# A change to a kernel

A Trainium2 kernel in Tile for eight cores. Each change is traced through the code before it is run; then its result is given, and at the end why.

## The inputs

From the reference program:

~~~python
kernel_name = 'mk_seq_postln_d1_jaxref_r4_7eecaf'
~~~

The reference program's inputs, by name, type and shape, before any split over the cores:

~~~text
L0_attn_x: bfloat16 [16, 512, 256]
L0_attn_qkv_w: bfloat16 [256, 768]
L0_attn_qkv_b: bfloat16 [768]
L0_attn_rq_w: bfloat16 [256, 64]
L0_attn_rq_b: bfloat16 [64]
L0_attn_rkv_w: bfloat16 [256, 128]
L0_attn_rkv_b: bfloat16 [128]
L0_attn_rout_w: bfloat16 [64, 256]
L0_attn_rout_b: bfloat16 [256]
L0_attn_out_w: bfloat16 [256, 256]
L0_attn_out_b: bfloat16 [256]
L0_attn_gl_w: bfloat16 [16, 1]
L0_attn_gr_w: bfloat16 [16, 1]
L0_ffn_w_up: bfloat16 [1024, 256]
L0_ffn_w_down: bfloat16 [256, 1024]
~~~

## The kernel

This version passes the check below.

~~~python
import numpy as np
import ml_dtypes
from concourse import bass, mybir
from concourse.libnrt import ArmIdentity, get_dma_mask_from_physical
from concourse.kernels.custom_comms.operand import DstId, remote_transfer
BF = mybir.dt.bfloat16
F32 = mybir.dt.float32
ACTF = mybir.ActivationFunctionType
OP = mybir.AluOpType
AX = mybir.AxisListType
ENG = mybir.EngineType
FORCE = False
PIECES = [(0, 0, 256), (0, 256, 256)] + [(1, 128 * m, 128) for m in range(4)]
def input_shard_spec():
    return {"L0_attn_x": (("core_a", "core_b", "hbm"), None, None)}
def _consts():
    bf = ml_dtypes.bfloat16
    p = np.arange(128)
    a = p[:, None]
    r = p[None, :]
    c = {}
    c["ident"] = np.eye(128)
    c["pool"] = (a // 8 == np.arange(16)[None, :])
    c["own"] = a < r
    prev = (a >= r) & ~((a == 0) & (r == 0))
    c["prev"] = prev
    c["blk"] = (a // 16 == r // 16)
    tok = np.arange(512)[None, :]
    c["lm"] = ((a % 64) < tok // 8)
    NEG = -1e30
    first = np.concatenate([np.zeros((128, 128), bool), (a < r).T], axis=1)
    rest = np.concatenate([prev.T, (a < r).T], axis=1)
    c["rm"] = np.where(np.concatenate([first, rest, rest, rest], axis=1), 0.0, NEG)
    lr = [np.tile(np.arange(64)[None, :] < (128 * n + a) // 8, (1, 2)) for n in range(4)]
    c["lrm"] = np.where(np.concatenate(lr, axis=1), 0.0, NEG)
    off, arrs, o = {}, [], 0
    for k, v in c.items():
        off[k] = (o, o + v.shape[1])
        o += v.shape[1]
        arrs.append(v.astype(np.float32))
    bfarr = np.concatenate(arrs, axis=1).astype(bf)
    km = (a // 16 == np.arange(8)[None, :]).astype(np.float32)
    sm = np.zeros((128, 4, 20), np.float32)
    sm[0, 0, :16] = 1
    sm[:8, 0, 16:] = 1
    sm = sm.reshape(128, 80)
    misc = np.zeros((128, 8), np.float32)
    misc[:, 0] = -0.5
    misc[:, 1] = 0.5
    misc[:, 2] = 1e-5
    misc[:, 3] = -16.0
    fparr = np.concatenate([km, sm, 1.0 - sm, misc, np.ones((128, 128))], axis=1).astype(np.float32)
    return bfarr, off, fparr
def _target(arm):
    base = arm.logical - arm.logical % 8
    for k in range(8):
        a = ArmIdentity(int(arm) // 8 * 8 + k, n=128)
        if a.logical == base:
            return a
    raise AssertionError
def _arrivals(arm):
    n = 0
    for k in range(8):
        a = int(arm) // 8 * 8 + k
        if a != int(arm):
            n += bin(get_dma_mask_from_physical(a, int(arm))).count("1")
    return n
def _bcast(ap, n, pos):
    l = [list(e) for e in ap.ap]
    l.insert(pos, [0, n])
    return bass.AP(ap.tensor, ap.offset, l)
def kernel(tc, ins, outs):
    nc = tc.nc
    x = ins["L0_attn_x"]
    out = outs[0]
    bfarr, off, fparr = _consts()
    cb_d = nc.inline_tensor(bfarr, name="cbf")
    cf_d = nc.inline_tensor(fparr, name="cfp")
    V, S, G, T = nc.vector, nc.scalar, nc.gpsimd, nc.tensor
    from contextlib import ExitStack
    with ExitStack() as es:
        cpool = es.enter_context(tc.sbuf_pool(name="cst", bufs=1))
        wk = es.enter_context(tc.sbuf_pool(name="wk", bufs=2))
        psS = es.enter_context(tc.psum_pool(name="psS", bufs=2))
        psA = es.enter_context(tc.psum_pool(name="psA", bufs=1))
        psG = es.enter_context(tc.psum_pool(name="psG", bufs=3))
        dpool = es.enter_context(tc.tile_pool(name="land", bufs=1, space=bass.MemoryType.DRAM))
        land = [dpool.tile([8, PIECES[i][2], 256], BF, name=f"ld{i}") for i in range(6)]
        ov = out.rearrange("(r b) s d -> b r s d", b=2)
        def ct(shape, dt, name):
            return cpool.tile(shape, dt, name=name)
        xt = ct([128, 2, 4, 256], BF, "xt")
        cb = ct([128, bfarr.shape[1]], BF, "cb")
        cf = ct([128, fparr.shape[1]], F32, "cf")
        wqkv = ct([128, 2, 768], BF, "wqkv")
        wl = ct([128, 2, 320], BF, "wl")
        brow = ct([8, 128], BF, "brow")
        bvr = ct([128, 320], BF, "bvr")
        wo = ct([128, 2, 256], BF, "wo")
        wr = ct([128, 256], BF, "wr")
        obr = ct([128, 256], BF, "obr")
        wun = ct([128, 2048], BF, "wun")
        wdn = ct([128, 2048], BF, "wdn")
        def W(k, v):
            return cb[:, off[k][0]:off[k][1]]
        zz = ct([128, 640], BF, "zz")
        V.memset(zz[:].bitcast(F32), 0.0)
        V.memset(brow[:], 0.0)
        nc.sync.dma_start(out=xt[:, 0], in_=x[0].rearrange("(m p) d -> p m d", p=128))
        e = off["prev"][0]
        nc.scalar.dma_start(out=cb[:, 0:e], in_=cb_d[:, 0:e])
        wq_v = ins["L0_attn_qkv_w"][:, :].rearrange("(k p) f -> p k f", p=128)
        nc.scalar.dma_start(out=wqkv[:, :, 256:512], in_=wq_v[:, :, 256:512])
        wrm = ct([128, 2], BF, "wrm")
        S.activation(out=wrm[:, 0:1], in_=zz[:, 0:1], func=ACTF.Exp)
        wps = psA.tile([128, 512], F32, name="wps", tag="A")
        for i in range(24):
            T.matmul(wps[:, 0:128], lhsT=zz[:, 0:128], rhs=zz[:, 128:256], start=True, stop=True)
        nc.sync.dma_start(out=brow[0:4, :], in_=ins["L0_attn_qkv_b"][0:512].rearrange("(c p) -> c p", p=128))
        nc.sync.dma_start(out=wqkv[:, :, 0:256], in_=wq_v[:, :, 0:256])
        nc.sync.dma_start(out=cf[:, 0:176], in_=cf_d[:, 0:176])
        nc.sync.dma_start(out=brow[4:5, 0:64], in_=ins["L0_attn_rq_b"][:].unsqueeze(0))
        nc.sync.dma_start(out=brow[5:6, 0:64], in_=ins["L0_attn_rkv_b"][0:64].unsqueeze(0))
        nc.sync.dma_start(out=wqkv[:, :, 512:768], in_=wq_v[:, :, 512:768])
        nc.sync.dma_start(out=bvr[:, 0:256], in_=ins["L0_attn_qkv_b"][512:768].partition_broadcast(128))
        nc.sync.dma_start(out=bvr[:, 256:320], in_=ins["L0_attn_rkv_b"][64:128].partition_broadcast(128))
        rkv_v = ins["L0_attn_rkv_w"][:, :].rearrange("(k p) f -> p k f", p=128)
        G.memset(wl[:, :, 64:256].rearrange("p k (a c) -> p k a c", a=3)[:, :, 0:3:2, :], 0.0)
        nc.gpsimd.dma_start(out=wl[:, :, 0:64], in_=ins["L0_attn_rq_w"][:, :].rearrange("(k p) f -> p k f", p=128))
        nc.gpsimd.dma_start(out=wl[:, :, 128:192], in_=rkv_v[:, :, 0:64])
        nc.gpsimd.dma_start(out=wl[:, :, 256:320], in_=rkv_v[:, :, 64:128])
        nc.sync.dma_start(out=xt[:, 1], in_=x[1].rearrange("(m p) d -> p m d", p=128))
        nc.sync.dma_start(out=wun[:].rearrange("p (t d) -> p t d", t=8), in_=ins["L0_ffn_w_up"][:, :].rearrange("(t p) d -> p t d", p=128))
        nc.sync.dma_start(out=cf[:, 176:], in_=cf_d[:, 176:])
        nc.sync.dma_start(out=wdn[:].rearrange("p (t d) -> p t d", t=2), in_=ins["L0_ffn_w_down"][:, :].rearrange("(t p) d -> p t d", p=128))
        grow = ct([2, 128], BF, "grow")
        for i, nm in ((0, "L0_attn_gl_w"), (1, "L0_attn_gr_w")):
            nc.sync.dma_start(out=grow[i:i + 1, :].rearrange("o (j e) -> o j e", e=16),
                              in_=_bcast(ins[nm][:, :].rearrange("e o -> o e"), 8, 1))
        nc.sync.dma_start(out=wo[:], in_=ins["L0_attn_out_w"][:, :].rearrange("(k p) f -> p k f", p=128))
        nc.sync.dma_start(out=cb[:, e:], in_=cb_d[:, e:])
        ident = W("ident", 0)
        own_m = W("own", 0)
        poolm = W("pool", 0)
        blk = W("blk", 0)
        lm = W("lm", 0)
        km_mask = cf[:, 0:8]
        smask = cf[:, 8:88].rearrange("p (m h) -> p m h", m=4)
        nsmask = cf[:, 88:168].rearrange("p (m h) -> p m h", m=4)
        misc = cf[:, 168:176]
        ones_f = cf[:, 176:304]
        xT = [ct([128, 2, 512], BF, f"xT{b}") for b in range(2)]
        plT = [ct([128, 2, 128], BF, f"plT{b}") for b in range(2)]
        qT = [ct([128, 2, 512], BF, f"qT{b}") for b in range(2)]
        kT = [ct([128, 2, 512], BF, f"kT{b}") for b in range(2)]
        kmk = [[ct([128, 8, 640], BF, f"kmk{b}{t}") for t in range(2)] for b in range(2)]
        vF = [ct([128, 5, 272], BF, f"vF{b}") for b in range(2)]
        rqT = ct([128, 2, 512], BF, "rqT")
        rkT = ct([128, 2, 64], BF, "rkT")
        rkb = ct([128, 2, 2, 128], BF, "rkb")
        rvb = ct([128, 2, 2, 34], BF, "rvb")
        dens = ct([128, 8, 20], F32, "dens")
        lo = ct([128, 8, 384], BF, "lo")
        lT = [ct([128, 3, 512], BF, f"lT{b}") for b in range(2)]
        uT = [ct([128, 2, 512], BF, f"uT{b}") for b in range(2)]
        bc = ct([128, 8], F32, "bc")
        for t in range(2):
            V.tensor_copy(out=kmk[0][t][:, :, 0:128], in_=_bcast(zz[:, 0:128], 8, 1))
        V.tensor_copy(out=kmk[1][0][:], in_=_bcast(zz[:], 8, 1))
        G.memset(rvb[:], 0.0)
        for jj in range(2):
            G.memset(rvb[64 * jj:64 * jj + 64, :, :, 17 * jj + 16:17 * jj + 17], 1.0)
        for b in range(2):
            G.memset(vF[b][:, 1:5, :].rearrange("p m (h e) -> p (m h) e", e=17)[:, :, 16:17], 1.0)
        G.memset(kmk[1][1][:].bitcast(F32), 0.0)
        for b in range(2):
            G.memset(vF[b][:, 0, :], 0.0)
        G.memset(lo[:, :, 320:384], 0.0)
        G.memset(lo[:, :, 320:321], 1.0)
        G.memset(wr[:], 0.0)
        G.memset(obr[:], 0.0)
        nc.sync.dma_start(out=wr[0:64, :], in_=ins["L0_attn_rout_w"][:, :])
        nc.sync.dma_start(out=wr[64:65, :], in_=ins["L0_attn_rout_b"][:].unsqueeze(0))
        nc.sync.dma_start(out=obr[64:65, :], in_=ins["L0_attn_out_b"][:].unsqueeze(0))
        def kmk_dma(b, t, q):
            for j in range(8):
                q[j % len(q)].dma_start(out=kmk[b][t][16 * j:16 * j + 16, j, 128:640], in_=kT[b][16 * j:16 * j + 16, t, :])
        def front(b):
            for k in range(2):
                px = psG.tile([128, 512], BF, name="px", tag="G")
                for m in range(4):
                    T.transpose(px[:, 128 * m:128 * m + 128], xt[:, b, m, 128 * k:128 * k + 128], ident)
                V.tensor_copy(out=xT[b][:, k, :], in_=px[:])
                if b == 1:
                    yield
            if b == 0:
                pb = psG.tile([128, 8], BF, name="pbc", tag="G")
                T.transpose(pb[:], brow[:], ident[0:8, 0:8])
                V.tensor_copy(out=bc[:, 0:6], in_=pb[:, 0:6])
            for t in range(2):
                pk = psG.tile([128, 512], F32, name="pk", tag="G")
                for k in range(2):
                    T.matmul(pk[:], lhsT=wqkv[:, k, 256 + 128 * t:384 + 128 * t], rhs=xT[b][:, k, :], start=k == 0, stop=k == 1)
                if b == 0 and t == 0:
                    S.activation(out=kT[b][:, t, :], in_=pk[:], func=ACTF.Identity, bias=bc[:, 2 + t:3 + t], scale=1.0)
                else:
                    V.tensor_scalar(out=kT[b][:, t, :], in0=pk[:], scalar1=bc[:, 2 + t:3 + t], scalar2=None, op0=OP.add)
                    if b == 1:
                        kmk_dma(b, t, [nc.sync])
                if b == 1:
                    yield
                pq = psG.tile([128, 512], F32, name="pq", tag="G")
                for k in range(2):
                    T.matmul(pq[:], lhsT=wqkv[:, k, 128 * t:128 * t + 128], rhs=xT[b][:, k, :], start=k == 0, stop=k == 1)
                if b == 0:
                    V.tensor_scalar(out=qT[b][:, t, :], in0=pq[:], scalar1=bc[:, t:t + 1], scalar2=None, op0=OP.add)
                    for j in (0, 5, 1, 6, 2, 7, 3, 4):
                        if j >= 5:
                            S.activation(out=kmk[b][t][:, j, 128:640], in_=kT[b][:, t, :], func=ACTF.Copy, scale=km_mask[:, j:j + 1])
                        else:
                            V.tensor_scalar(out=kmk[b][t][:, j, 128:640], in0=kT[b][:, t, :], scalar1=km_mask[:, j:j + 1], scalar2=None, op0=OP.mult)
                else:
                    V.tensor_scalar(out=qT[b][:, t, :], in0=pq[:], scalar1=bc[:, t:t + 1], scalar2=None, op0=OP.add)
                yield
            for m in range(4):
                pv = psG.tile([128, 256], F32, name="pv", tag="G")
                for k in range(2):
                    T.matmul(pv[:], lhsT=xT[b][:, k, 128 * m:128 * m + 128], rhs=wqkv[:, k, 512:768], start=k == 0, stop=k == 1)
                vv = vF[b][:, 1 + m, :].rearrange("p (h e) -> p h e", e=17)[:, :, 0:16]
                V.tensor_tensor(out=vv, in0=pv[:].rearrange("p (h e) -> p h e", e=16), in1=bvr[:, 0:256].rearrange("p (h e) -> p h e", e=16), op=OP.add)
                if m % 2:
                    yield
            pp = psG.tile([128, 2, 64], F32, name="pp", tag="G")
            for k in range(2):
                for m in range(4):
                    T.matmul(pp[:, k, 16 * m:16 * m + 16], lhsT=xt[:, b, m, 128 * k:128 * k + 128], rhs=poolm, start=True, stop=True)
            V.tensor_copy(out=plT[b][:, :, :].rearrange("p k (d l) -> p k d l", d=2), in_=_bcast(pp[:], 2, 2))
            pr = psG.tile([128, 512], F32, name="pr", tag="G")
            for k in range(2):
                T.matmul(pr[:], lhsT=wl[:, k, 0:128], rhs=xT[b][:, k, :], start=k == 0, stop=k == 1)
            V.tensor_scalar(out=rqT[:, b, :], in0=pr[:], scalar1=bc[:, 4:5], scalar2=None, op0=OP.add)
            yield
            prk = psG.tile([128, 128], F32, name="prk", tag="G")
            for k in range(2):
                T.matmul(prk[:, 0:64], lhsT=wl[:, k, 128:256], rhs=plT[b][:, k, 0:64], start=k == 0, stop=k == 1)
            for k in range(2):
                T.matmul(prk[:, 64:128], lhsT=plT[b][:, k, :], rhs=wl[:, k, 256:320], start=k == 0, stop=k == 1)
            V.tensor_scalar(out=rkT[:, b, :], in0=prk[:, 0:64], scalar1=0.125, scalar2=bc[:, 5:6], op0=OP.mult, op1=OP.add)
            for j in range(4):
                V.tensor_scalar(out=rkb[:, b, j // 2, 64 * (j % 2):64 * (j % 2) + 64], in0=rkT[:, b, :], scalar1=km_mask[:, j:j + 1], scalar2=None, op0=OP.mult)
            for jj in range(2):
                V.scalar_tensor_tensor(
                    out=rvb[64 * jj:64 * jj + 64, b, :, 17 * jj:17 * jj + 16],
                    in0=prk[64 * jj:64 * jj + 64, 64:128].rearrange("p (g j e) -> p g j e", j=2, e=16)[:, :, jj, :], scalar=0.125,
                    in1=bvr[64 * jj:64 * jj + 64, 256:320].rearrange("p (g j e) -> p g j e", j=2, e=16)[:, :, jj, :],
                    op0=OP.mult, op1=OP.add)
            yield
        def lat_scores(b):
            pls = []
            for p in range(2):
                pz = psG.tile([128, 512], F32, name="pz", tag="G")
                T.matmul(pz[:], lhsT=rkb[:, b, p, :], rhs=rqT[:, b, :], start=True, stop=True)
                pl = wk.tile([128, 512], BF, name=f"pl{p}")
                S.activation(out=pl[:], in_=pz[:], func=ACTF.Exp, scale=0.25)
                V.tensor_tensor(out=pl[:], in0=pl[:], in1=lm, op=OP.mult)
                pls.append(pl)
            return pls
        def scores(b, n, t, prev):
            ps = psS.tile([128, 1024], F32, name="ps", tag="S")
            c = 128 * n + (0 if prev else 128)
            for j in range(8):
                T.matmul(ps[:, 128 * j:128 * j + 128], lhsT=kmk[b][t][:, j, c:c + 128], rhs=qT[b][:, t, 128 * n:128 * n + 128], start=True, stop=True)
            pt = wk.tile([128, 1024], BF, name="pt", bufs=6)
            S.activation(out=pt[:], in_=ps[:], func=ACTF.Exp, bias=misc[:, 3:4], scale=0.25)
            pm = pt[:].rearrange("p (h r) -> p h r", h=8)
            if not prev and t == 1 and n in (0, 2, 3):
                G.affine_select(out=pm, in_=pm, pattern=[[0, 8], [1, 128]], base=-1, channel_multiplier=-1, compare_op=OP.is_ge, fill=0.0)
            elif prev:
                G.affine_select(out=pm, in_=pm, pattern=[[0, 8], [-128, 128]], base=-1, channel_multiplier=129, compare_op=OP.is_ge, fill=0.0)
            else:
                V.tensor_tensor(out=pm, in0=pm, in1=_bcast(own_m, 8, 1), op=OP.mult)
            return pt
        def av(b, n, t, tiles, pa):
            for j in range(8):
                h = 8 * t + j
                o = pa[:, 17 * h:17 * h + 17]
                if n > 0:
                    T.matmul(o, lhsT=tiles[1][:, 128 * j:128 * j + 128], rhs=vF[b][:, n, 17 * h:17 * h + 17], start=True, stop=False)
                T.matmul(o, lhsT=tiles[0][:, 128 * j:128 * j + 128], rhs=vF[b][:, 1 + n, 17 * h:17 * h + 17], start=n == 0, stop=True)
        def finish_block(b, n, pls, pa):
            for p in range(2):
                T.matmul(pa[:, 272 + 34 * p:306 + 34 * p], lhsT=pls[p][:, 128 * n:128 * n + 128], rhs=rvb[:, b, p, :], start=True, stop=True)
            hp = tc.high_priority(400)
            hp.__enter__()
            pav = pa[:, 0:340].rearrange("p (h e) -> p h e", e=17)
            dn = dens[:, 4 * b + n, :]
            V.tensor_tensor(out=dn, in0=pav[:, :, 16], in1=smask[:, n, :], op=OP.add)
            rc = wk.tile([128, 20], F32, name="rc")
            V.reciprocal(out=rc[:], in_=dn)
            V.tensor_tensor(out=lo[:, 4 * b + n, 0:320].rearrange("p (h e) -> p h e", e=16), in0=pav[:, :, 0:16], in1=_bcast(rc[:], 16, 2), op=OP.mult)
            hp.__exit__(None, None, None)
        def attention(b):
            pls = []
            pend = []
            pas = {}
            def flush():
                n, t, tiles = pend.pop(0)
                if t == 0:
                    pas[n] = psA.tile([128, 512], F32, name="pa", tag="A")
                av(b, n, t, tiles, pas[n])
                if t == 1:
                    finish_block(b, n, pls, pas[n])
            for n in range(4):
                for t in range(2):
                    if (n, t) == (1, 0):
                        pls.extend(lat_scores(b))
                    tiles = [scores(b, n, t, False)]
                    if n > 0:
                        tiles.append(scores(b, n, t, True))
                    pend.append((n, t, tiles))
                    if len(pend) > 2:
                        flush()
                    yield
            flush()
            flush()
            yield
        def flag(bs):
            w = 80 * len(bs)
            d = dens[:, 4 * bs[0]:4 * bs[0] + 4 * len(bs), :].rearrange("p m h -> p (m h)")
            hp = tc.high_priority(400)
            hp.__enter__()
            c1 = wk.tile([128, 160], BF, name="c1")
            V.tensor_scalar(out=c1[:, 0:w], in0=d, scalar1=1e-30, scalar2=None, op0=OP.is_ge)
            c2 = wk.tile([128, 160], BF, name="c2")
            V.scalar_tensor_tensor(out=c2[:, 0:w], in0=d, scalar=1e30, in1=c1[:, 0:w], op0=OP.is_le, op1=OP.mult)
            hp.__exit__(None, None, None)
            return c2, w
        def load_flag(c2, w):
            pf = psA.tile([1, 160], F32, name="pf", tag="A")
            T.matmul(pf[:, 0:w], lhsT=ones_b[:], rhs=c2[:, 0:w], start=True, stop=True)
            fi = wk.tile([1, 1], mybir.dt.int32, name="fi")
            with nc.allow_low_precision("exact count"):
                V.tensor_reduce(out=fi[:], in_=pf[:, 0:w], axis=AX.X, op=OP.add)
            return nc.values_load(fi[0:1, 0:1], min_val=0, max_val=128 * w), 128 * w
        def safe_attention(b):
            rm = W("rm", 0).rearrange("p (n c) -> p n c", n=4)
            lrm = W("lrm", 0).rearrange("p (n c) -> p n c", n=4)
            with tc.For_i(0, 4, 1) as n:
                q0 = bass.ds(n * 128, 128)
                pa = psG.tile([128, 512], F32, name="spa", tag="G")
                for u in range(10):
                    lat = u >= 8
                    t, jp = u // 4, u % 4
                    w = 64 if lat else 256
                    ps = psG.tile([128, 2, w], F32, name="sps", tag="G")
                    if lat:
                        T.matmul(ps[:].rearrange("p a c -> p (a c)"), lhsT=rqT[:, b, q0], rhs=rkb[:, b, u - 8, :], start=True, stop=True)
                        madd = lrm[:, bass.ds(n, 1), :].rearrange("p o (a c) -> p (o a) c", a=2)
                    else:
                        for i in range(2):
                            T.matmul(ps[:, i, :], lhsT=qT[b][:, t, q0], rhs=kmk[b][t][:, 2 * jp + i, bass.ds(n * 128, 256)], start=True, stop=True)
                        madd = _bcast(rm[:, bass.ds(n, 1), :].rearrange("p o c -> p (o c)"), 2, 1)
                    sm = wk.tile([128, 2, w], F32, name=f"sm{w}", bufs=1)
                    V.scalar_tensor_tensor(out=sm[:], in0=ps[:], scalar=0.25, in1=madd, op0=OP.mult, op1=OP.add)
                    mx = wk.tile([128, 2], F32, name="mx", bufs=1)
                    V.tensor_reduce(out=mx[:], in_=sm[:], axis=AX.X, op=OP.max)
                    V.tensor_scalar(out=mx[:], in0=mx[:], scalar1=-1.0, scalar2=None, op0=OP.mult)
                    sp = wk.tile([128, 2, w], BF, name=f"sp{w}", bufs=1)
                    for i in range(2):
                        S.activation(out=sp[:, i, :], in_=sm[:, i, :], func=ACTF.Exp, bias=mx[:, i:i + 1], scale=1.0)
                    nt = w // 64
                    pt = psG.tile([128, 4, 128], BF, name="spt", tag="G")
                    flat = sp[:].rearrange("p a c -> p (a c)")
                    nt = w * 2 // 128
                    for i in range(nt):
                        T.transpose(pt[:, i, :], flat[:, 128 * i:128 * i + 128], ident)
                    st = wk.tile([128, 4, 128], BF, name="sst", bufs=1)
                    V.tensor_copy(out=st[:, 0:nt, :], in_=pt[:, 0:nt, :])
                    if lat:
                        p = u - 8
                        T.matmul(pa[:, 272 + 34 * p:306 + 34 * p], lhsT=st[:, 0, :], rhs=rvb[:, b, p, :], start=True, stop=True)
                    else:
                        for i in range(2):
                            h = 8 * t + 2 * jp + i
                            for k in range(2):
                                T.matmul(pa[:, 17 * h:17 * h + 17], lhsT=st[:, 2 * i + k, :],
                                         rhs=vF[b][:, bass.ds(n + k, 1), 17 * h:17 * h + 17].rearrange("p o e -> p (o e)"), start=k == 0, stop=k == 1)
                pav = pa[:, 0:340].rearrange("p (h e) -> p h e", e=17)
                rc = wk.tile([128, 20], F32, name="src", bufs=1)
                V.reciprocal(out=rc[:], in_=pav[:, :, 16])
                V.tensor_tensor(out=rc[:], in0=rc[:], in1=nsmask[:, bass.ds(n, 1), :].rearrange("p o h -> p (o h)"), op=OP.mult)
                V.tensor_tensor(out=lo[:, bass.ds(n + 4 * b, 1), 0:320].rearrange("p o (h e) -> p (o h) e", e=16), in0=pav[:, :, 0:16], in1=_bcast(rc[:], 16, 2), op=OP.mult)
        def guard(bs, flagged, after=ACTF.Exp):
            r, full = load_flag(*flagged)
            with tc.If(r < (1000000 if FORCE else full), preferred_fallthrough_block=False):
                for b in bs:
                    safe_attention(b)
                if after != ACTF.Exp:
                    S.activation(out=wrm[:, 1:2], in_=zz[:, 0:1], func=after)
        glb = ct([128, 128], BF, "glb")
        grb = ct([128, 128], BF, "grb")
        rwT = ct([128, 2, 128], BF, "rwT")
        RG = ct([128, 256], BF, "RG")
        RW = ct([128, 256], BF, "RW")
        nwr = ct([128, 256], BF, "nwr")
        woh = ct([128, 2, 256], BF, "woh")
        ones_b = ct([128, 1], BF, "onesb")
        V.memset(ones_b[:], 1.0)
        def gate_weights():
            pt_ = psG.tile([128, 260], BF, name="prt", tag="G")
            for t in range(2):
                T.transpose(pt_[:, 128 * t:128 * t + 128], wr[:, 128 * t:128 * t + 128], ident)
            T.transpose(pt_[:, 256:258], grow[:], ident[0:2, 0:2])
            V.tensor_copy(out=rwT[:], in_=pt_[:, 0:256].rearrange("p (t c) -> p t c", t=2))
            V.tensor_copy(out=bc[:, 6:8], in_=pt_[:, 256:258])
            V.tensor_scalar(out=grb[:], in0=blk, scalar1=bc[:, 7:8], scalar2=None, op0=OP.mult)
            V.tensor_scalar(out=glb[:], in0=blk, scalar1=bc[:, 6:7], scalar2=None, op0=OP.mult)
            V.tensor_scalar(out=woh[:], in0=wo[:], scalar1=0.5, scalar2=None, op0=OP.mult)
            V.tensor_scalar(out=nwr[:], in0=wr[:], scalar1=-1.0, scalar2=None, op0=OP.mult)
            yield
            pg = psG.tile([128, 512], F32, name="pg", tag="G")
            for t in range(2):
                T.matmul(pg[:, 128 * t:128 * t + 128], lhsT=rwT[:, t, :], rhs=grb[:], start=True, stop=True)
            V.tensor_copy(out=RG[:], in_=pg[:, 0:256])
            for t in range(2):
                T.matmul(pg[:, 256:512], lhsT=rwT[:, t, :], rhs=wo[:, t, :], start=t == 0, stop=t == 1)
            V.tensor_tensor(out=RW[:], in0=pg[:, 256:512], in1=obr[:], op=OP.add)
            yield
        wuT = ct([128, 2, 1024], BF, "wuT")
        wdT = ct([128, 8, 256], BF, "wdT")
        def ternary(src, which):
            sc = wk.tile([128, 2048], BF, name=f"sc{which}", bufs=1)
            ab = wk.tile([128, 1], F32, name="ab")
            S.activation(out=sc[:], in_=src[:], func=ACTF.Abs, accum_out=ab[:])
            yield
            pb = psG.tile([128, 1], F32, name="pb", tag="G")
            T.matmul(pb[:], lhsT=ones_f, rhs=ab[:], start=True, stop=True)
            th = wk.tile([128, 2], F32, name="th")
            V.tensor_scalar(out=th[:, 0:1], in0=pb[:], scalar1=0.5 / 262144.0, scalar2=None, op0=OP.mult)
            V.tensor_scalar(out=th[:, 1:2], in0=pb[:], scalar1=-0.5 / 262144.0, scalar2=None, op0=OP.mult)
            ng = wk.tile([128, 2048], BF, name=f"ng{which}", bufs=1)
            V.tensor_scalar(out=ng[:], in0=src[:], scalar1=th[:, 1:2], scalar2=None, op0=OP.is_lt)
            yield
            V.tensor_scalar(out=sc[:], in0=src[:], scalar1=th[:, 0:1], scalar2=None, op0=OP.is_gt)
            for c in range(2):
                V.tensor_tensor(out=ng[:, 1024 * c:1024 * c + 1024], in0=sc[:, 1024 * c:1024 * c + 1024], in1=ng[:, 1024 * c:1024 * c + 1024], op=OP.subtract)
            yield
            yield
            for hf in range(2):
                pw = psG.tile([128, 1024], BF, name="pw", tag="G")
                if which == 0:
                    for ft in range(8):
                        T.transpose(pw[:, 128 * ft:128 * ft + 128], ng[:, 256 * ft + 128 * hf:256 * ft + 128 * hf + 128], ident)
                    V.tensor_copy(out=wuT[:, hf, :], in_=pw[:])
                else:
                    for f4 in range(4):
                        ft = 4 * hf + f4
                        for dt in range(2):
                            T.transpose(pw[:, 256 * f4 + 128 * dt:256 * f4 + 128 * dt + 128], ng[:, 1024 * dt + 128 * ft:1024 * dt + 128 * ft + 128], ident)
                    V.tensor_copy(out=wdT[:, 4 * hf:4 * hf + 4, :], in_=pw[:].rearrange("p (f d) -> p f d", f=4))
                yield
        xn = ct([128, 2, 4, 256], BF, "xn")
        xnT = [[ct([128, 2, 256], BF, f"xnT{b}{mp}") for mp in range(2)] for b in range(2)]
        t1s = ct([128, 8], F32, "t1s")
        e2s = ct([128, 8], F32, "e2s")
        def gate(b):
            for n in range(4):
                ptr = psG.tile([128, 384], BF, name="ptr", tag="G")
                for t in range(3):
                    T.transpose(ptr[:, 128 * t:128 * t + 128], lo[:, 4 * b + n, 128 * t:128 * t + 128], ident)
                V.tensor_copy(out=lT[b][:, :, 128 * n:128 * n + 128], in_=ptr[:].rearrange("p (t c) -> p t c", t=3))
                if n % 2:
                    yield
            for t in range(2):
                pz = psG.tile([128, 512], F32, name="pgz", tag="G")
                T.matmul(pz[:], lhsT=glb[:], rhs=lT[b][:, t, :], start=True, stop=False)
                T.matmul(pz[:], lhsT=RG[:, 128 * t:128 * t + 128], rhs=lT[b][:, 2, :], start=False, stop=True)
                th = wk.tile([128, 512], BF, name="gth")
                S.activation(out=th[:], in_=pz[:], func=ACTF.Tanh, scale=0.5)
                pr = psG.tile([128, 512], F32, name="pgr", tag="G")
                T.matmul(pr[:], lhsT=ident, rhs=lT[b][:, t, :], start=True, stop=False)
                T.matmul(pr[:], lhsT=nwr[:, 128 * t:128 * t + 128], rhs=lT[b][:, 2, :], start=False, stop=True)
                V.scalar_tensor_tensor(out=uT[b][:, t, :], in0=th[:], scalar=1.0, in1=pr[:], op0=OP.add, op1=OP.mult)
                yield
        def ln1(b, mp):
            po = psG.tile([128, 2, 256], F32, name="po", tag="G")
            mv = wk.tile([128, 2, 2], F32, name="mv")
            c = slice(4 * b + 2 * mp, 4 * b + 2 * mp + 2)
            for i in range(2):
                m = 2 * mp + i
                sl = slice(128 * m, 128 * m + 128)
                for t in range(2):
                    T.matmul(po[:, i, :], lhsT=uT[b][:, t, sl], rhs=woh[:, t, :], start=t == 0, stop=False)
                T.matmul(po[:, i, :], lhsT=lT[b][:, 2, sl], rhs=RW[:], start=False, stop=False)
                for k in range(2):
                    T.matmul(po[:, i, 128 * k:128 * k + 128], lhsT=xT[b][:, k, sl], rhs=ident, start=False, stop=k == 1)
            for i in range(2):
                st = wk.tile([128, 6], F32, name="st")
                V.bn_stats(out=st[:], in_=po[:, i, :])
                V.bn_aggr(out=mv[:, i, :], in_=st[:])
            vv = wk.tile([128, 2, 2], F32, name="vv")
            V.tensor_tensor(out=vv[:], in0=_bcast(mv[:, :, 1], 2, 2), in1=_bcast(misc[:, 2:6:3], 2, 1), op=OP.add)
            rs = wk.tile([128, 2, 2], F32, name="rs")
            G.tensor_tensor(out=rs[:], in0=vv[:], in1=_bcast(misc[:, 0:2], 2, 1), op=OP.pow)
            t1 = t1s[:, c]
            V.tensor_tensor(out=t1, in0=rs[:, :, 0], in1=rs[:, :, 1], op=OP.mult)
            V.tensor_scalar(out=t1, in0=t1, scalar1=1e-8, scalar2=None, op0=OP.add)
            V.reciprocal(out=t1, in_=t1)
            s2 = wk.tile([128, 2], F32, name="s2")
            V.tensor_tensor(out=s2[:], in0=rs[:, :, 0], in1=t1, op=OP.mult)
            nb = wk.tile([128, 2], F32, name="nb")
            V.scalar_tensor_tensor(out=nb[:, 0:1], in0=mv[:, 0, 0:1], scalar=-1.0, in1=s2[:, 0:1], op0=OP.mult, op1=OP.mult)
            V.scalar_tensor_tensor(out=e2s[:, c], in0=t1, scalar=1e-5, in1=t1, op0=OP.mult, op1=OP.mult)
            S.activation(out=xn[:, b, 2 * mp, :], in_=po[:, 0, :], func=ACTF.Identity, bias=nb[:, 0:1], scale=s2[:, 0:1])
            V.tensor_scalar(out=xn[:, b, 2 * mp + 1, :], in0=po[:, 1, :], scalar1=mv[:, 1, 0:1], scalar2=s2[:, 1:2], op0=OP.subtract, op1=OP.mult)
            yield
        def xnorm_t(b, mp):
            xnp = psG.tile([128, 2, 2, 128], BF, name="xnp", tag="G")
            for i in range(2):
                for k in range(2):
                    T.transpose(xnp[:, k, i, :], xn[:, b, 2 * mp + i, 128 * k:128 * k + 128], ident)
            V.tensor_copy(out=xnT[b][mp][:].rearrange("p k (i c) -> p k i c", i=2), in_=xnp[:])
            yield
        hT = [[[ct([128, 4, 256], BF, f"hT{b}{mp}{q}") for q in range(2)] for mp in range(2)] for b in range(2)]
        h2 = [[[ct([128, 4, 256], BF, f"h2{b}{mp}{q}") for q in range(2)] for mp in range(2)] for b in range(2)]
        om = [ct([128, PIECES[i][2] // 128, 256], BF, f"om{i}") for i in range(6)]
        def up(b, mp):
            for q in range(2):
                ph = psS.tile([128, 4, 256], F32, name="ph", tag="S")
                for i in range(4):
                    ft = 4 * q + i
                    for k in range(2):
                        T.matmul(ph[:, i, :], lhsT=wuT[:, k, 128 * ft:128 * ft + 128], rhs=xnT[b][mp][:, k, :], start=k == 0, stop=k == 1)
                hh = hT[b][mp][q]
                S.activation(out=hh[:], in_=ph[:], func=ACTF.Gelu)
                eng = G if b == 0 and q == 0 else V
                eng.tensor_tensor(out=h2[b][mp][q][:], in0=hh[:], in1=hh[:], op=OP.mult)
                yield
        def down(b, mp):
            c = slice(4 * b + 2 * mp, 4 * b + 2 * mp + 2)
            pss = psA.tile([128, 2], F32, name="pss", tag="A")
            pds = psG.tile([128, 2, 256], F32, name="pds", tag="G")
            ri = wk.tile([128, 2], F32, name="ri")
            mv = wk.tile([128, 2, 2], F32, name="mw")
            y = wk.tile([128, 2, 256], F32, name="y")
            rs = wk.tile([128, 2], F32, name="rt")
            for i in range(2):
                sl = slice(128 * i, 128 * i + 128)
                for ft in range(8):
                    T.matmul(pds[:, i, :], lhsT=hT[b][mp][ft // 4][:, ft % 4, sl], rhs=wdT[:, ft, :], start=ft == 0, stop=ft == 7)
                if i == 0:
                    for mm in range(2):
                        for ft in range(8):
                            T.matmul(pss[:, mm:mm + 1], lhsT=h2[b][mp][ft // 4][:, ft % 4, 128 * mm:128 * mm + 128], rhs=ones_b[:], start=ft == 0, stop=ft == 7)
                    if b == 0:
                        V.tensor_scalar(out=ri[:], in0=pss[:], scalar1=1.0 / 1024.0, scalar2=None, op0=OP.mult)
                        G.tensor_tensor(out=ri[:], in0=ri[:], in1=_bcast(misc[:, 1], 2, 1), op=OP.pow)
                    else:
                        S.activation(out=ri[:], in_=pss[:], func=ACTF.Sqrt, scale=1.0 / 1024.0)
                    V.tensor_scalar(out=ri[:], in0=ri[:], scalar1=1e-8, scalar2=None, op0=OP.add)
                    V.reciprocal(out=ri[:], in_=ri[:])
                    V.tensor_tensor(out=ri[:], in0=ri[:], in1=t1s[:, c], op=OP.mult)
            yield
            for i in range(2):
                m = 2 * mp + i
                V.scalar_tensor_tensor(out=y[:, i, :], in0=pds[:, i, :], scalar=ri[:, i:i + 1], in1=xn[:, b, m, :], op0=OP.mult, op1=OP.add)
                st = wk.tile([128, 6], F32, name="su")
                V.bn_stats(out=st[:], in_=y[:, i, :])
                V.bn_aggr(out=mv[:, i, :], in_=st[:])
                if b == 1:
                    S.activation(out=rs[:, i:i + 1], in_=mv[:, i, 1:2], func=ACTF.Sqrt, bias=e2s[:, 4 * b + m:4 * b + m + 1], scale=1.0)
                    V.reciprocal(out=rs[:, i:i + 1], in_=rs[:, i:i + 1])
                    V.tensor_scalar(out=om[2 + m][:, 0, :], in0=y[:, i, :], scalar1=mv[:, i, 0:1], scalar2=rs[:, i:i + 1], op0=OP.subtract, op1=OP.mult)
            if b == 0:
                vv = wk.tile([128, 2], F32, name="vw")
                V.tensor_tensor(out=vv[:], in0=mv[:, :, 1], in1=e2s[:, c], op=OP.add)
                G.tensor_tensor(out=rs[:], in0=vv[:], in1=_bcast(misc[:, 0], 2, 1), op=OP.pow)
                for i in range(2):
                    V.tensor_scalar(out=om[mp][:, i, :], in0=y[:, i, :], scalar1=mv[:, i, 0:1], scalar2=rs[:, i:i + 1], op0=OP.subtract, op1=OP.mult)
            yield
        def send(cc, ids):
            for arm in tc.SwitchCoreId([ENG.Pool, ENG.SP], n=128):
                me = arm.logical % 8
                if me == 0:
                    if ids[0] == 0:
                        cc.wait_entry_barrier(synchronizes=[l[:] for l in land])
                    for i in ids:
                        cc.wait_inc(cc.sems[i], _arrivals(arm), acquire=[land[i][:]])
                    for i in ids:
                        b, o, w = PIECES[i]
                        nc.sync.dma_start(out=ov[b, 0, o:o + w, :].rearrange("(m p) d -> p m d", p=128), in_=om[i][:])
                        nc.sync.dma_start(out=ov[b, 1:8, o:o + w, :], in_=land[i][1:8])
                else:
                    tgt = _target(arm)
                    mask = get_dma_mask_from_physical(int(arm), int(tgt))
                    for i in ids:
                        cc.remote_dma_fused([remote_transfer(
                            dst_ids=[DstId(tgt.pa.rid, tgt.pa.pnc)], dma_engine_mask=mask,
                            remote_sem=cc.sems[i].sem, src=om[i][:],
                            dst=land[i][me].rearrange("(m p) d -> p m d", p=128))])
        def run(g, k=1000):
            for _ in range(k):
                if next(g, 0) == 0:
                    return
        def chain(*gs):
            for g in gs:
                yield from g
        def gap(k):
            for _ in range(k):
                yield
        def weave(main, fill, k):
            while next(main, 0) != 0:
                run(fill, k)
            run(fill)
        es.enter_context(tc.manual_schedule(engines={ENG.PE}))
        fr0, fr1 = front(0), front(1)
        at0, at1 = attention(0), attention(1)
        t0, t1_ = ternary(wun, 0), ternary(wdn, 1)
        gw = gate_weights()
        run(fr0, 1)
        run(at0, 1)
        run(fr0, 1)
        run(at0, 1)
        run(fr0)
        run(t0, 1)
        run(at0, 1)
        run(fr1, 3)
        run(at0, 1)
        run(t1_, 1)
        run(fr1, 3)
        run(at0, 1)
        run(fr1, 2)
        run(t0, 1)
        run(at0, 1)
        run(fr1)
        run(t0, 1)
        run(gw, 1)
        run(at0, 1)
        run(t1_, 1)
        run(gw)
        run(at0, 1)
        run(t1_, 1)
        run(t0, 3)
        run(at0)
        f0 = flag([0])
        run(at1, 1)
        run(t0)
        run(at1, 1)
        run(t1_, 3)
        guard([0], f0)
        run(at1, 1)
        run(t1_)
        g0 = gate(0)
        run(g0, 1)
        for k in range(3):
            run(at1, 1)
            run(g0, 1)
        run(at1, 1)
        run(ln1(0, 0))
        run(at1, 1)
        run(ln1(0, 1))
        run(at1)
        run(xnorm_t(0, 0))
        run(xnorm_t(0, 1))
        f1 = flag([1])
        with tc.collective(replica_groups=[list(range(8))], shared_outs=[l[:] for l in land], sems=6) as cc:
            u = up(0, 0)
            run(u, 1)
            guard([1], f1, ACTF.Gelu)
            g1 = gate(1)
            run(g1, 2)
            run(u)
            run(g1, 1)
            u = up(0, 1)
            run(u, 1)
            run(g1)
            run(u)
            run(down(0, 0))
            run(ln1(1, 0))
            run(ln1(1, 1))
            run(down(0, 1))
            send(cc, [0, 1])
            for mp in range(2):
                run(xnorm_t(1, mp))
                run(up(1, mp))
            run(down(1, 0))
            run(down(1, 1))
            send(cc, [2, 3, 4, 5])
~~~

## The check

Each version is built for the chip and then run in the instruction-level simulator with its race detector on. The run must end, and the outputs must be finite and agree with the reference within bounds. A version can fail by a data race, a semaphore race, a deadlock, NaN or inf, wrong values, a read of memory that it has not written, or a refusal by the build. The simulator fills memory that was never written with NaN and refuses most reads of bytes that still belong to an earlier tile. Tile gives a tile its slot at its first write; tiles of one tag take their slots in the order in which the code first writes them, while other ready work may be reordered; a deadlock over slots is found when the kernel is built. The race detector takes semaphore waits and drains, with what follows from them, as order. Queue order serves between TensorE's matmuls and transposes, except in the row-tile case below; on another engine it does not order a compute instruction's write after an earlier compute instruction's read, whatever the distance. It also counts as data races, when nothing orders them, two engines on one PSUM bank and 32-partition quadrant, reads included; two matmuls from different row tiles of one tiling mode into one bank and quadrant; and two Pool instructions in which different Q7 cores both read or both write the same 16 partitions, the cores being counted from each operand's start partition. A wait on an engine's compute instruction covers its earlier compute instructions. Most reads of SBUF or PSUM bytes last written under another tensor's name are refused, padding included.

## Change 1, to the kernel above

~~~diff
--- before.py
+++ after.py
@@ -185,61 +185,56 @@
         def kmk_dma(b, t, q):
             for j in range(8):
                 q[j % len(q)].dma_start(out=kmk[b][t][16 * j:16 * j + 16, j, 128:640], in_=kT[b][16 * j:16 * j + 16, t, :])
-        def front(b):
+        def f_x(b):
             for k in range(2):
                 px = psG.tile([128, 512], BF, name="px", tag="G")
                 for m in range(4):
                     T.transpose(px[:, 128 * m:128 * m + 128], xt[:, b, m, 128 * k:128 * k + 128], ident)
                 V.tensor_copy(out=xT[b][:, k, :], in_=px[:])
-                if b == 1:
-                    yield
-            if b == 0:
-                pb = psG.tile([128, 8], BF, name="pbc", tag="G")
-                T.transpose(pb[:], brow[:], ident[0:8, 0:8])
-                V.tensor_copy(out=bc[:, 0:6], in_=pb[:, 0:6])
-            for t in range(2):
-                pk = psG.tile([128, 512], F32, name="pk", tag="G")
-                for k in range(2):
-                    T.matmul(pk[:], lhsT=wqkv[:, k, 256 + 128 * t:384 + 128 * t], rhs=xT[b][:, k, :], start=k == 0, stop=k == 1)
-                if b == 0 and t == 0:
-                    S.activation(out=kT[b][:, t, :], in_=pk[:], func=ACTF.Identity, bias=bc[:, 2 + t:3 + t], scale=1.0)
+        def f_bias():
+            pb = psG.tile([128, 8], BF, name="pbc", tag="G")
+            T.transpose(pb[:], brow[:], ident[0:8, 0:8])
+            V.tensor_copy(out=bc[:, 0:6], in_=pb[:, 0:6])
+        def f_k(b, t, eng):
+            pk = psG.tile([128, 512], F32, name="pk", tag="G")
+            for k in range(2):
+                T.matmul(pk[:], lhsT=wqkv[:, k, 256 + 128 * t:384 + 128 * t], rhs=xT[b][:, k, :], start=k == 0, stop=k == 1)
+            if eng is S:
+                S.activation(out=kT[b][:, t, :], in_=pk[:], func=ACTF.Identity, bias=bc[:, 2 + t:3 + t], scale=1.0)
+            else:
+                V.tensor_scalar(out=kT[b][:, t, :], in0=pk[:], scalar1=bc[:, 2 + t:3 + t], scalar2=None, op0=OP.add)
+            if b == 1:
+                kmk_dma(b, t, [nc.sync])
+        def f_q(b, t):
+            pq = psG.tile([128, 512], F32, name="pq", tag="G")
+            for k in range(2):
+                T.matmul(pq[:], lhsT=wqkv[:, k, 128 * t:128 * t + 128], rhs=xT[b][:, k, :], start=k == 0, stop=k == 1)
+            V.tensor_scalar(out=qT[b][:, t, :], in0=pq[:], scalar1=bc[:, t:t + 1], scalar2=None, op0=OP.add)
+        def f_mask(b, t):
+            for j in (0, 5, 1, 6, 2, 7, 3, 4):
+                if j >= 5:
+                    S.activation(out=kmk[b][t][:, j, 128:640], in_=kT[b][:, t, :], func=ACTF.Copy, scale=km_mask[:, j:j + 1])
                 else:
-                    V.tensor_scalar(out=kT[b][:, t, :], in0=pk[:], scalar1=bc[:, 2 + t:3 + t], scalar2=None, op0=OP.add)
-                    if b == 1:
-                        kmk_dma(b, t, [nc.sync])
-                if b == 1:
-                    yield
-                pq = psG.tile([128, 512], F32, name="pq", tag="G")
-                for k in range(2):
-                    T.matmul(pq[:], lhsT=wqkv[:, k, 128 * t:128 * t + 128], rhs=xT[b][:, k, :], start=k == 0, stop=k == 1)
-                if b == 0:
-                    V.tensor_scalar(out=qT[b][:, t, :], in0=pq[:], scalar1=bc[:, t:t + 1], scalar2=None, op0=OP.add)
-                    for j in (0, 5, 1, 6, 2, 7, 3, 4):
-                        if j >= 5:
-                            S.activation(out=kmk[b][t][:, j, 128:640], in_=kT[b][:, t, :], func=ACTF.Copy, scale=km_mask[:, j:j + 1])
-                        else:
-                            V.tensor_scalar(out=kmk[b][t][:, j, 128:640], in0=kT[b][:, t, :], scalar1=km_mask[:, j:j + 1], scalar2=None, op0=OP.mult)
-                else:
-                    V.tensor_scalar(out=qT[b][:, t, :], in0=pq[:], scalar1=bc[:, t:t + 1], scalar2=None, op0=OP.add)
-                yield
-            for m in range(4):
+                    V.tensor_scalar(out=kmk[b][t][:, j, 128:640], in0=kT[b][:, t, :], scalar1=km_mask[:, j:j + 1], scalar2=None, op0=OP.mult)
+        def f_v(b, ms):
+            for m in ms:
                 pv = psG.tile([128, 256], F32, name="pv", tag="G")
                 for k in range(2):
                     T.matmul(pv[:], lhsT=xT[b][:, k, 128 * m:128 * m + 128], rhs=wqkv[:, k, 512:768], start=k == 0, stop=k == 1)
                 vv = vF[b][:, 1 + m, :].rearrange("p (h e) -> p h e", e=17)[:, :, 0:16]
                 V.tensor_tensor(out=vv, in0=pv[:].rearrange("p (h e) -> p h e", e=16), in1=bvr[:, 0:256].rearrange("p (h e) -> p h e", e=16), op=OP.add)
-                if m % 2:
-                    yield
+        def f_pool(b):
             pp = psG.tile([128, 2, 64], F32, name="pp", tag="G")
             for k in range(2):
                 for m in range(4):
                     T.matmul(pp[:, k, 16 * m:16 * m + 16], lhsT=xt[:, b, m, 128 * k:128 * k + 128], rhs=poolm, start=True, stop=True)
-            V.tensor_copy(out=plT[b][:, :, :].rearrange("p k (d l) -> p k d l", d=2), in_=_bcast(pp[:], 2, 2))
+            V.tensor_copy(out=plT[b][:].rearrange("p k (d l) -> p k d l", d=2), in_=_bcast(pp[:], 2, 2))
+        def f_rq(b):
             pr = psG.tile([128, 512], F32, name="pr", tag="G")
             for k in range(2):
                 T.matmul(pr[:], lhsT=wl[:, k, 0:128], rhs=xT[b][:, k, :], start=k == 0, stop=k == 1)
             V.tensor_scalar(out=rqT[:, b, :], in0=pr[:], scalar1=bc[:, 4:5], scalar2=None, op0=OP.add)
-            yield
+        def f_rk(b):
             prk = psG.tile([128, 128], F32, name="prk", tag="G")
             for k in range(2):
                 T.matmul(prk[:, 0:64], lhsT=wl[:, k, 128:256], rhs=plT[b][:, k, 0:64], start=k == 0, stop=k == 1)
@@ -254,7 +249,6 @@
                     in0=prk[64 * jj:64 * jj + 64, 64:128].rearrange("p (g j e) -> p g j e", j=2, e=16)[:, :, jj, :], scalar=0.125,
                     in1=bvr[64 * jj:64 * jj + 64, 256:320].rearrange("p (g j e) -> p g j e", j=2, e=16)[:, :, jj, :],
                     op0=OP.mult, op1=OP.add)
-            yield
         def lat_scores(b):
             pls = []
             for p in range(2):
@@ -299,31 +293,23 @@
             V.reciprocal(out=rc[:], in_=dn)
             V.tensor_tensor(out=lo[:, 4 * b + n, 0:320].rearrange("p (h e) -> p h e", e=16), in0=pav[:, :, 0:16], in1=_bcast(rc[:], 16, 2), op=OP.mult)
             hp.__exit__(None, None, None)
-        def attention(b):
-            pls = []
-            pend = []
-            pas = {}
-            def flush():
-                n, t, tiles = pend.pop(0)
-                if t == 0:
-                    pas[n] = psA.tile([128, 512], F32, name="pa", tag="A")
-                av(b, n, t, tiles, pas[n])
-                if t == 1:
-                    finish_block(b, n, pls, pas[n])
-            for n in range(4):
-                for t in range(2):
-                    if (n, t) == (1, 0):
-                        pls.extend(lat_scores(b))
-                    tiles = [scores(b, n, t, False)]
-                    if n > 0:
-                        tiles.append(scores(b, n, t, True))
-                    pend.append((n, t, tiles))
-                    if len(pend) > 2:
-                        flush()
-                    yield
-            flush()
-            flush()
-            yield
+        pls = {}
+        pend = []
+        pas = {}
+        def flush():
+            b, n, t, tiles = pend.pop(0)
+            if t == 0:
+                pas[b, n] = psA.tile([128, 512], F32, name="pa", tag="A")
+            av(b, n, t, tiles, pas[b, n])
+            if t == 1:
+                finish_block(b, n, pls[b], pas[b, n])
+        def step(b, n, t):
+            tiles = [scores(b, n, t, False)]
+            if n > 0:
+                tiles.append(scores(b, n, t, True))
+            pend.append((b, n, t, tiles))
+            if len(pend) > 2:
+                flush()
         def flag(bs):
             w = 80 * len(bs)
             d = dens[:, 4 * bs[0]:4 * bs[0] + 4 * len(bs), :].rearrange("p m h -> p (m h)")
@@ -483,6 +469,8 @@
                 V.scalar_tensor_tensor(out=uT[b][:, t, :], in0=th[:], scalar=1.0, in1=pr[:], op0=OP.add, op1=OP.mult)
                 yield
         def ln1(b, mp):
+            hp = tc.high_priority(300)
+            hp.__enter__()
             po = psG.tile([128, 2, 256], F32, name="po", tag="G")
             mv = wk.tile([128, 2, 2], F32, name="mv")
             c = slice(4 * b + 2 * mp, 4 * b + 2 * mp + 2)
@@ -513,6 +501,7 @@
             V.scalar_tensor_tensor(out=e2s[:, c], in0=t1, scalar=1e-5, in1=t1, op0=OP.mult, op1=OP.mult)
             S.activation(out=xn[:, b, 2 * mp, :], in_=po[:, 0, :], func=ACTF.Identity, bias=nb[:, 0:1], scale=s2[:, 0:1])
             V.tensor_scalar(out=xn[:, b, 2 * mp + 1, :], in0=po[:, 1, :], scalar1=mv[:, 1, 0:1], scalar2=s2[:, 1:2], op0=OP.subtract, op1=OP.mult)
+            hp.__exit__(None, None, None)
             yield
         def xnorm_t(b, mp):
             xnp = psG.tile([128, 2, 2, 128], BF, name="xnp", tag="G")
@@ -612,56 +601,72 @@
             while next(main, 0) != 0:
                 run(fill, k)
             run(fill)
-        es.enter_context(tc.manual_schedule(engines={ENG.PE}))
-        fr0, fr1 = front(0), front(1)
-        at0, at1 = attention(0), attention(1)
+        es.enter_context(tc.manual_schedule(engines={ENG.PE, ENG.Activation}))
         t0, t1_ = ternary(wun, 0), ternary(wdn, 1)
         gw = gate_weights()
-        run(fr0, 1)
-        run(at0, 1)
-        run(fr0, 1)
-        run(at0, 1)
-        run(fr0)
+        f_x(0)
+        f_bias()
+        f_k(0, 0, S)
+        f_q(0, 0)
+        f_mask(0, 0)
+        f_k(0, 1, V)
+        f_q(0, 1)
+        step(0, 0, 0)
+        f_mask(0, 1)
+        f_v(0, range(4))
+        f_pool(0)
+        step(0, 0, 1)
+        f_rq(0)
+        f_rk(0)
+        step(0, 1, 0)
+        f_x(1)
+        pls[0] = lat_scores(0)
+        step(0, 1, 1)
+        f_k(1, 0, V)
+        f_k(1, 1, V)
         run(t0, 1)
-        run(at0, 1)
-        run(fr1, 3)
-        run(at0, 1)
+        step(0, 2, 0)
+        f_q(1, 0)
+        f_q(1, 1)
+        step(0, 2, 1)
+        f_v(1, range(2))
+        f_pool(1)
+        run(t0, 1)
+        step(0, 3, 0)
+        f_v(1, range(2, 4))
+        f_rq(1)
+        f_rk(1)
+        run(t0, 1)
         run(t1_, 1)
-        run(fr1, 3)
-        run(at0, 1)
-        run(fr1, 2)
-        run(t0, 1)
-        run(at0, 1)
-        run(fr1)
-        run(t0, 1)
+        step(0, 3, 1)
         run(gw, 1)
-        run(at0, 1)
+        run(t1_, 1)
+        step(1, 0, 0)
         run(t1_, 1)
         run(gw)
-        run(at0, 1)
-        run(t1_, 1)
         run(t0, 3)
-        run(at0)
+        step(1, 0, 1)
+        pls[1] = lat_scores(1)
+        run(t0)
         f0 = flag([0])
-        run(at1, 1)
-        run(t0)
-        run(at1, 1)
+        step(1, 1, 0)
         run(t1_, 3)
         guard([0], f0)
-        run(at1, 1)
+        step(1, 1, 1)
         run(t1_)
         g0 = gate(0)
+        run(g0, 2)
+        step(1, 2, 0)
         run(g0, 1)
-        for k in range(3):
-            run(at1, 1)
-            run(g0, 1)
-        run(at1, 1)
+        step(1, 2, 1)
+        run(g0)
+        step(1, 3, 0)
         run(ln1(0, 0))
-        run(at1, 1)
+        step(1, 3, 1)
         run(ln1(0, 1))
-        run(at1)
+        flush()
         run(xnorm_t(0, 0))
-        run(xnorm_t(0, 1))
+        flush()
         f1 = flag([1])
         with tc.collective(replica_groups=[list(range(8))], shared_outs=[l[:] for l in land], sems=6) as cc:
             u = up(0, 0)
@@ -670,16 +675,18 @@
             g1 = gate(1)
             run(g1, 2)
             run(u)
+            run(xnorm_t(0, 1))
             run(g1, 1)
             u = up(0, 1)
             run(u, 1)
             run(g1)
             run(u)
-            run(down(0, 0))
             run(ln1(1, 0))
             run(ln1(1, 1))
+            run(down(0, 0))
+            send(cc, [0])
             run(down(0, 1))
-            send(cc, [0, 1])
+            send(cc, [1])
             for mp in range(2):
                 run(xnorm_t(1, mp))
                 run(up(1, mp))
~~~

### Trace

1. The hunks, in the diff's order.
 - `front(b)` is split into `f_x`, `f_bias`, `f_k`, `f_q`, `f_mask`, `f_v`, `f_pool`, `f_rq`, `f_rk`. They touch xT, bc, kT, kmk, qT, vF, plT, rqT, rkT, rkb, rvb and psG tag "G" (3 slots).
 - `attention(b)` becomes shared dicts `pls`, `pas`, one shared list `pend`, and `flush()`, `step(b, n, t)`. They touch psS tag "S" (2 slots), `pt` (6 slots) and psA tag "A" (1 slot).
 - `ln1` gets `tc.high_priority(300)` around its body.
 - `manual_schedule` takes ENG.Activation beside ENG.PE.
 - The main order is rewritten around `step`, `flush`, `lat_scores`, `guard`, `gate` and `ln1`.
 - In the collective, `xnorm_t(0, 1)` and `down(0, 0)` move, and `send(cc, [0, 1])` becomes two calls.

2. Split front, batch 0. Does each reader follow its writer? `f_x(0)` writes both halves of xT[0], `f_bias` writes bc[:, 0:6], `f_k(0, 0, S)` writes kT[0][:, 0] with bc column 2, `f_q(0, 0)` writes qT, and `f_mask(0, 0)` fills kmk[0][0][:, j, 128:640] for all eight j. `step(0, 0, 0)` reads t=0 only. `f_mask(0, 1)` precedes `step(0, 0, 1)`. `f_v(0, range(4))` fills vF blocks 1 to 4 before the first flush. Block 0 and the columns e=16 come from the unchanged G.memset lines. Closed.

3. Split front, batch 1. `f_k(1, 0, V)` and `f_k(1, 1, V)` write kT[1] and start `kmk_dma`, into kmk[1] areas zeroed earlier by the V.tensor_copy and the G.memset. `f_q(1, ·)` precedes `step(1, 0, 0)`. For `lat_scores(1)`, `f_rq(1)` and `f_rk(1)` were issued before `step(0, 3, 1)`, and `f_pool(1)` before that. Every byte has its writer under the same name. Closed.

4. Is `pls[b]` set before `finish_block` needs it? Running `pend` by hand, as entries (b,n,t):
 - step(0,0,0): length 1. step(0,0,1): length 2. step(0,1,0): length 3, flushes (0,0,0), which has t=0 and needs no `pls`.
 - `pls[0] = lat_scores(0)`, then step(0,1,1) flushes (0,0,1), which reads `pls[0]`. In order.
 - step(0,2,0) flushes (0,1,0); step(0,2,1) flushes (0,1,1); step(0,3,0) flushes (0,2,0); step(0,3,1) flushes (0,2,1).
 - step(1,0,0) flushes (0,3,0); step(1,0,1) flushes (0,3,1), completing batch 0. Then `pls[1]` is set and `flag([0])` reads complete dens.
 - step(1,1,0) flushes (1,0,0).
 - step(1,1,1) flushes (1,0,1), with `pls[1]` present.
 No KeyError and no early read of dens. Closed.

5. `pt` slots: at most two waiting entries of two tiles plus two new ones, so 6 tiles for `bufs=6`. The flush that frees the oldest pair comes in PE order before the next step's scores. Closed.

6. psA tag "A" has one slot. Its pool is `psA = ... bufs=1`, and its tiles are `wps`, every `pa`, `pf` in `load_flag`, and `pss` in `down`. A `pa` lives from `flush` of (b,n,0), where `av` writes it first, to `flush` of (b,n,1), where `finish_block` writes columns 272 to 339 and VectorE reads `pav`. Does any other tag "A" tile come between two such flushes? From step 4:
 - step(1,1,0) flushes (1,0,0): `pas[1, 0] = psA.tile(...)`, first written by the `av` matmuls of t=0.
 - next are `run(t1_, 3)` and `guard([0], f0)`.
 - `guard` calls `load_flag`: `pf = psA.tile([1, 160], F32, name="pf", tag="A")`, first written by `T.matmul(pf[:, 0:w], lhsT=ones_b[:], ...)`.
 - only afterwards does step(1,1,1) flush (1,0,1), with the remaining matmuls into `pas[1, 0]` and the reads in `finish_block`.
 So `pf` is wanted while `pas[1, 0]` is half filled.

7. Could the scheduler step around this by moving the rest of block (1,0) ahead of `pf`? `manual_schedule` holds PE in code order. The `av` matmuls of (1,0,1) come after the `pf` matmul on PE. The `pf` matmul waits for the slot. The slot is released only after all accessors of `pas[1, 0]`, and those include the later `av` matmuls. That is a cycle, independent of timing. `tc.If(r < full)` also needs `r`, which comes from `fi`, which is reduced from `pf`.

8. Is there a spare bank or another slot? psS tiles of 4 KiB take 2 banks each, times 2 slots, so 4 banks; psG has 3, psA 1. That is all 8 banks (the Trainium skill's PSUM page: 8 banks of 2 KiB per partition), and the tag has one slot in any case.

9. Why did the earlier order not meet this? There `run(at0)` emptied batch 0's own `pend`, and two `run(at1, 1)` calls put (0,0) and (0,1) in batch 1's list with no flush, as `len(pend) > 2` was false. The first batch-1 `pa` was created after `guard([0], f0)`. The shared `pend` carries two batch-0 entries over, so batch 1's flushes begin two steps sooner. This confirms step 6.

10. Second guard: before `guard([1], f1, ACTF.Gelu)` both remaining `flush()` calls have run, (1,3,0) and (1,3,1), so no `pa` is open. `down`'s `pss` comes later still. Closed.

11. ScalarE in code order: each ACT instruction reads a tile whose PE writer was issued earlier, for instance `f_mask` after `f_k`, `scores` Exp after its matmuls, and `ln1`'s Identity after `po`. `ternary`'s Abs reads DMA-loaded weights. No cycle comes from ACT alone. `high_priority` in `ln1` changes rank only; the dependencies stay.

12. Collective: `xnorm_t(0, 1)` precedes `up(0, 1)`, which reads xnT[0][1]. `down(0, 0)` follows `up(0, 0)` and `run(ln1(1, 1))`. `send(cc, [0])` has `ids[0] == 0` and takes the entry barrier; `send(cc, [1])` waits on sems[1] only, after it on the same core. Each piece keeps its own semaphore. Closed.

13. Weighing: one fault, certain on every schedule. `pf` needs the single tag "A" slot held by `pas[1, 0]`, whose last accessors are queued behind `pf` on the manually ordered PE. Slot cycles are found when the kernel is built, so nothing in simulation is met first. The forecast is a deadlock at build.

Verdict before the run: it deadlocks (chance of passing: 3 in 100).

### Result

The version deadlocked.

~~~text
concourse.bass_interp.DeadlockException: Deadlock detected!
Tile pf_915 (needed by I-916, InstMatmult from kernel.py::326) is waiting for a slot of tag 'A' of pool 'psA' (bufs=1); all of that tag's slots are held by pa_886.
If the tiles on a line above must be live at the same time, raise bufs= for their tag or give some of them another tag.
Core 0, ins I-918, InstTensorReduce from kernel.py::329 deadlocked waiting for instruction I-916, InstMatmult from kernel.py::326 to complete in instruction I-918
Core 0, ins I-920, InstTensorLoad from kernel.py::330 deadlocked waiting for instruction I-918, InstTensorReduce from kernel.py::329 to complete in instruction I-920
Core 0, ins I-921, InstTensorLoad from kernel.py::330 deadlocked waiting for instruction I-918, InstTensorReduce from kernel.py::329 to complete in instruction I-921
Core 0, ins I-922, InstTensorLoad from kernel.py::330 deadlocked waiting for instruction I-916, InstMatmult from kernel.py::326 to start in instruction I-922
Core 0, ins I-927, InstRegisterAlu from kernel.py::330 deadlocked waiting for instruction I-924, InstTensorLoad from kernel.py::330 to start in instruction I-927
Core 0, ins I-929, InstRegisterAlu from kernel.py::330 deadlocked waiting for instruction I-924, InstTensorLoad from kernel.py::330 to start in instruction I-929
Core 0, ins I-931, InstRegisterAlu from kernel.py::330 deadlocked waiting f
~~~

## Trying a fix

Steps 6 and 7 found this fault: `pf_915`, needed by matmul I-916, waits for the one `psA` slot of tag 'A', which `pa_886`, `pas[1, 0]`, holds until step(1,1,1) flushes (1,0,1). I-918 and the loads follow. Moving `guard([0], f0)` behind that step closes the tile and keeps the shared `pend`.

~~~diff
--- before.py
+++ after.py
@@ -652,6 +652,6 @@
         step(1, 1, 0)
         run(t1_, 3)
+        step(1, 1, 1)
         guard([0], f0)
-        step(1, 1, 1)
         run(t1_)
         g0 = gate(0)
~~~

After step(1,1,1), `pend` holds only (1,1,0) and (1,1,1), and `pas[1, 1]` does not exist yet, so `pf` finds the slot free once block (1,0) is read. The guard still precedes `gate(0)`, the reader of `lo`. No tile is added; at most four `pt` tiles stay live over the `If`, of six. What remains is a second fault in the collective part or in ScalarE's manual order, which the build had not yet reached; none is visible. Chance of passing: 84 in 100.

The patched version passed the check.

The run confirms that moving `guard([0], f0)` cures the deadlock, and the check finds no second fault behind it; the patched version was not run on a chip. No tile is added and every other line of the change stays. What is given up is the guard's place ahead of `step(1, 1, 1)`, with that step's work after the `If`. The second guard needs no mending, since both `flush()` calls precede it.

## Why change 1 failed

The rule is the check's: a tile gets its slot at its first write, and tiles of one tag are first written in code order. With `bufs=1`, a tile may not be first written between the two halves of another tile of its tag when a manually ordered PE does all these writes. Before the change, the guard came after two batch-1 steps, when no batch-1 entry had yet been flushed; that place protected these lines.

On a chip. The build stops while the instructions are being ordered, so no program exists and nothing reaches a chip.

The trace in hindsight. The forecast was right. Steps 6 and 7 decided it, and they hold.

Step 9 is false in "so batch 1's flushes begin two steps sooner". The first batch-1 entry, (1,0,0), is flushed in batch 1's third step in both versions. What moved is the guard: formerly after two batch-1 steps, in the failing version after three.

Step 11 is false in "each ACT instruction reads a tile whose PE writer was issued earlier": `f_mask` reads `kT`, which ScalarE or VectorE writes.

Step 12 is false in "`send(cc, [1])` waits on sems[1] only, after it on the same core". Here `cc.wait_inc` declares the count, with `land[1]` in `acquire=`, and holds no engine. On the receiving core it is the later DMA that reads `land[1]` that waits for `sems[1]`. The step's conclusion does not depend on this, since each piece has its own semaphore and its own buffer.

The patched version's pass bears out the conclusions of steps 2 to 5 and 10 to 12 as far as the check goes. In it `pf` still uses tag "A" at the second guard, so step 10 was exercised too.

To carry over. When steps are reordered on a manually scheduled engine, list for each tag the tiles that are first written while its slots are all held; for a one-slot tag these are the tiles of that tag first written between the first write and the last use of the tile holding it. Look in particular at a guard or flag tile placed between two halves of an accumulator of that tag.
